# A change to a kernel

A Trainium2 kernel in Tile for eight cores. Each change is traced through the code before it is run; then its result is given, and at the end why.

## The inputs

From the reference program:

~~~python
kernel_name = 'mk_flamingo_gated_d1_seqx_r4_f24a72'
~~~

The reference program's inputs, by name, type and shape, before any split over the cores:

~~~text
x: bfloat16 [32, 128, 512]
ctx_1024: bfloat16 [32, 128, 256]
fside_BxSx2_0: bfloat16 [32, 128, 2]
g_xattn: bfloat16 [1]
g_ffn: bfloat16 [1]
L0_xattn_Wq: bfloat16 [512, 512]
L0_xattn_Wkv: bfloat16 [256, 1024]
L0_xattn_Wout: bfloat16 [512, 512]
L0_xattn_bout: bfloat16 [512]
L0_ffn_w1: bfloat16 [2048, 512]
L0_ffn_b1: bfloat16 [2048]
L0_ffn_ln_g: bfloat16 [2048]
L0_ffn_ln_b: bfloat16 [2048]
L0_ffn_w2: bfloat16 [512, 2048]
L0_ffn_b2: bfloat16 [512]
~~~

## The kernel

This version passes the check below.

~~~python
import math
from contextlib import ExitStack
import ml_dtypes
import numpy as np
import concourse.bass as bass
from concourse import mybir
from concourse.libnrt import (
    PhysicalAddress,
    get_dma_mask_from_physical,
    logical_to_physical_core_id,
)
ALU = mybir.AluOpType
ACT = mybir.ActivationFunctionType
AX = mybir.AxisListType
ET = mybir.EngineType
BF = mybir.dt.bfloat16
F32 = mybir.dt.float32
U16 = mybir.dt.uint16
MAGIC = 12582912.0
EPS = 1e-5
RE = math.sqrt(1.0 + EPS)
SAFE = 240.0**2
ALLC = ("core_a", "core_b", "hbm")
def input_shard_spec():
    return {
        "x": (ALLC, None, None),
        "ctx_1024": (ALLC, None, None),
        "fside_BxSx2_0": (ALLC, None, None),
        "L0_ffn_w1": (ALLC, None),
        "L0_ffn_w2": (None, ALLC),
    }
def _consts():
    ident = np.eye(128, dtype=np.float32)
    perm = np.zeros((128, 128), np.float32)
    blk = np.zeros((128, 4, 32), np.float32)
    small = np.zeros((128, 4), np.float32)
    fq = np.zeros((2, 128), np.float64)
    for m in range(128):
        perm[m ^ 1, m] = -1.0 if m % 2 == 0 else 1.0
        d = m % 16
        fq[d // 8, m] = 10000.0 ** (-((d % 8) // 2) / 4.0) / (2 * math.pi)
        small[m, (m % 32) // 16] = 1.0
        small[m, 2] = 1.570796
        small[m, 3] = MAGIC
        for c in range(4):
            blk[m, c, 8 * c + m // 16] = 1.0
    bf = ml_dtypes.bfloat16
    hi = fq.astype(bf)
    mid = (fq - hi.astype(np.float64)).astype(bf)
    lo = (fq - hi.astype(np.float64) - mid.astype(np.float64)).astype(bf)
    freq = np.stack([hi, mid, lo]).reshape(3, 256)
    big = np.concatenate([ident, perm, blk.reshape(128, 128)], axis=1).astype(bf)
    return big, small, freq
def kernel(tc, ins, outs):
    nc = tc.nc
    V, A, G, T, SP = nc.vector, nc.scalar, nc.gpsimd, nc.tensor, nc.sync
    big, small, freq = _consts()
    big_d = nc.inline_tensor(big, name="cbig")
    small_d = nc.inline_tensor(small, name="csmall")
    freq_d = nc.inline_tensor(freq, name="cfreq")
    out = outs[0]
    groups = [list(range(8))]
    with ExitStack() as es:
        P = es.enter_context(tc.tile_pool(name="p", bufs=1))
        W = es.enter_context(tc.tile_pool(name="w", bufs=2))
        PS = es.enter_context(tc.tile_pool(name="ps", bufs=2, space=bass.MemoryType.PSUM))
        es2 = ExitStack()
        E = es2.enter_context(tc.tile_pool(name="e", bufs=1))
        def st(shape, dt, name):
            return P.tile(shape, dt, name=name)
        def et(shape, dt, name, bufs=1):
            return E.tile(shape, dt, name=name, bufs=bufs)
        cb = st([128, 384], BF, "cb")
        cs = st([128, 4], F32, "cs")
        x_s = st([128, 4, 512], BF, "x_s")
        wo = st([128, 4, 512], BF, "wo")
        gb_b = st([128, 2048], BF, "gb_b")
        bb_b = st([128, 2048], BF, "bb_b")
        b1p = st([128, 2048], BF, "b1p")
        bout_b = st([128, 512], BF, "bout_b")
        b2_b = st([128, 512], BF, "b2_b")
        gates = st([128, 2], BF, "gates")
        fq = et([3, 256], BF, "fq")
        pos3 = et([3, 512, 2], BF, "pos3")
        ctx_s = et([128, 4, 256], BF, "ctx_s")
        wkv = et([128, 2, 1024], BF, "wkv")
        wq = et([128, 4, 512], BF, "wq")
        w1s = et([128, 2, 512], BF, "w1s")
        w2s = et([128, 4, 256], BF, "w2s")
        xv = ins["x"].rearrange("b p f -> p b f")
        SP.dma_start(out=x_s[:, 0:2, :], in_=xv[:, 0:2, :])
        A.dma_start(out=ctx_s[:], in_=ins["ctx_1024"].rearrange("b p f -> p b f"))
        SP.dma_start(out=x_s[:, 2:4, :], in_=xv[:, 2:4, :])
        A.dma_start(out=cb[:], in_=big_d[:, :])
        SP.dma_start(
            out=pos3[:].rearrange("p t a -> p (t a)"),
            in_=ins["fside_BxSx2_0"].rearrange("b s a -> (b s a)").partition_broadcast(3),
        )
        A.dma_start(out=fq[:], in_=freq_d[:, :])
        A.dma_start(out=cs[:], in_=small_d[:, :])
        SP.dma_start(out=wkv[:], in_=ins["L0_xattn_Wkv"].rearrange("(c p) f -> p c f", p=128))
        SP.dma_start(out=wq[:], in_=ins["L0_xattn_Wq"].rearrange("(c p) f -> p c f", p=128))
        SP.dma_start(out=w1s[:], in_=ins["L0_ffn_w1"].rearrange("(c p) f -> p c f", p=128))
        SP.dma_start(out=w2s[:], in_=ins["L0_ffn_w2"].rearrange("(c p) f -> p c f", p=128))
        G.dma_start(out=gates[:, 0:1], in_=ins["g_xattn"][:].partition_broadcast(128))
        G.dma_start(out=gates[:, 1:2], in_=ins["g_ffn"][:].partition_broadcast(128))
        SP.dma_start(out=bout_b[:], in_=ins["L0_xattn_bout"][:].partition_broadcast(128))
        SP.dma_start(out=wo[:], in_=ins["L0_xattn_Wout"].rearrange("(c p) f -> p c f", p=128))
        SP.dma_start(out=b2_b[:], in_=ins["L0_ffn_b2"][:].partition_broadcast(128))
        SP.dma_start(out=gb_b[:], in_=ins["L0_ffn_ln_g"][:].partition_broadcast(128))
        SP.dma_start(out=bb_b[:], in_=ins["L0_ffn_ln_b"][:].partition_broadcast(128))
        ident = cb[:, 0:128]
        perm = cb[:, 128:256]
        wup = et([128, 512], BF, "wup")
        ones_bf = st([128, 128], BF, "ones_bf")
        ones_f = st([128, 128], F32, "ones_f")
        nhalf_c = st([128, 4], F32, "nhalf_c")
        vaug = st([128, 4, 32, 17], BF, "vaug")
        tg = st([128, 2], F32, "tg")
        warm = et([128, 1], F32, "warm")
        tb1 = et([128, 512], F32, "tb1")
        tb2 = st([128, 512], F32, "tb2")
        xb = st([128, 4, 512], F32, "xb")
        ctxT = et([128, 2, 512], BF, "ctxT")
        cosT = et([128, 512], BF, "cosT")
        sinT = et([128, 512], BF, "sinT")
        k_a = et([128, 512], F32, "tk")
        d_a = et([128, 512], F32, "td")
        mv = st([128, 4, 2], F32, "mv")
        rs1 = st([128, 4], F32, "rs1")
        xT = et([128, 4, 512], BF, "xT")
        kT = st([128, 4, 512], BF, "kT")
        qT = st([128, 4, 2, 512], BF, "qT")
        nrm = st([32, 2, 4], F32, "nrm")
        wsum = st([128, 2], F32, "wsum")
        junk = et([128, 1024], BF, "junk")
        wsum_all = st([128, 8, 2], F32, "wsum_all")
        C2 = cosT[:].unsqueeze(1).to_broadcast([128, 2, 512])
        S2 = sinT[:].unsqueeze(1).to_broadcast([128, 2, 512])
        def proj(cp, lhs, rhs, nk):
            ps = PS.tile([128, 2, 512], F32, name="proj", tag="S")
            for j in range(2):
                c = 2 * cp + j
                for kc in range(nk):
                    T.matmul(ps[:, j, :], lhsT=lhs(kc, c), rhs=rhs(kc), start=(kc == 0), stop=(kc == nk - 1))
            raw = et([128, 2, 512], BF, "raw", 2)
            A.copy(raw[:], ps[:])
            sq = et([128, 2, 512], BF, "sq", 4)
            G.tensor_tensor(sq[:], raw[:], raw[:], op=ALU.mult)
            return raw, sq
        def rot(raw):
            tcos = et([128, 2, 512], BF, "tcos", 2)
            tsin = et([128, 2, 512], BF, "tsin", 2)
            V.tensor_tensor(tcos[:], raw[:], C2, op=ALU.mult)
            V.tensor_tensor(tsin[:], raw[:], S2, op=ALU.mult)
            return tcos, tsin
        def rope(cp, ts, is_q):
            for j in range(2):
                c = 2 * cp + j
                pr = PS.tile([128, 512], F32, name="prope", tag="M")
                T.matmul(pr[:], lhsT=ident, rhs=ts[0][:, j, :], start=True, stop=False)
                T.matmul(pr[:], lhsT=perm, rhs=ts[1][:, j, :], start=False, stop=True)
                if is_q:
                    A.activation(qT[:, c, 0, :], pr[:], ACT.Identity, scale=cs[:, 0:1])
                    V.tensor_scalar(qT[:, c, 1, :], pr[:], cs[:, 1:2], None, op0=ALU.mult)
                else:
                    A.copy(kT[:, c, :], pr[:])
        def norms(sqs, i):
            pn = PS.tile([32, 512], F32, name="pnrm", tag="V")
            for c in range(4):
                T.matmul(pn[:], lhsT=cb[:, 256 + 32 * c : 288 + 32 * c], rhs=sqs[c // 2][:, c % 2, :], start=(c == 0), stop=(c == 3))
            V.tensor_reduce(nrm[:, i, :], pn[:].rearrange("p (b t) -> p b t", b=4), axis=AX.X, op=ALU.max)
        def values(b):
            ps = PS.tile([128, 512], F32, name="pvv", tag="M")
            for kc in range(2):
                T.matmul(ps[:], lhsT=ctxT[:, kc, b * 128 : (b + 1) * 128], rhs=wkv[:, kc, 512:1024], start=(kc == 0), stop=(kc == 1))
            A.copy(vaug[:, b, :, 0:16], ps[:].rearrange("p (h d) -> p h d", d=16))
        def stats(b):
            s6 = et([128, 6], F32, "s6", 4)
            V.bn_stats(s6[:], x_s[:, b, :])
            V.bn_aggr(mv[:, b, :], s6[:])
        def kproj(cp):
            return proj(cp, lambda kc, c: wkv[:, kc, c * 128 : (c + 1) * 128], lambda kc: ctxT[:, kc, :], 2)
        def qproj(cp):
            return proj(cp, lambda kc, c: wq[:, kc, c * 128 : (c + 1) * 128], lambda kc: xT[:, kc, :], 4)
        with tc.manual_schedule(engines={ET.PE, ET.DVE, ET.Activation, ET.Pool}):
            V.memset(wup[:], 0.0)
            V.memset(ones_bf[:], 1.0)
            V.memset(ones_f[:], 1.0)
            V.memset(nhalf_c[:], -0.5)
            A.activation(warm[:], nhalf_c[:, 0:1], ACT.Sin)
            G.memset(vaug[:, :, :, 16:17], 1.0)
            G.memset(b1p[:], 0.0)
            SP.dma_start(out=b1p[0:1, :], in_=ins["L0_ffn_b1"][:].unsqueeze(0))
            wu = PS.tile([128, 512], F32, name="wu", tag="M")
            for _ in range(9):
                T.matmul(wu[:], lhsT=ones_bf[:], rhs=wup[:], start=True, stop=True)
            stats(0)
            stats(1)
            for b in range(4):
                tp = PS.tile([128, 2, 128], BF, name="tpc", tag="V")
                for c in range(2):
                    T.transpose(tp[:, c, :], ctx_s[:, b, c * 128 : (c + 1) * 128], ident)
                (A.copy if b % 2 == 0 else V.tensor_copy)(ctxT[:, :, b * 128 : (b + 1) * 128], tp[:])
                if b == 1:
                    stats(2)
                    stats(3)
                    V.tensor_scalar(rs1[:], mv[:, :, 1], EPS, None, op0=ALU.add)
                    G.tensor_tensor(rs1[:], rs1[:], nhalf_c[:], op=ALU.pow)
            pa = PS.tile([128, 512], F32, name="pang", tag="M")
            T.matmul(pa[:], lhsT=fq[:, 0:128], rhs=pos3[:, :, 0], start=True, stop=False)
            T.matmul(pa[:], lhsT=fq[:, 128:256], rhs=pos3[:, :, 1], start=False, stop=True)
            for _ in range(5):
                T.matmul(wu[:], lhsT=ones_bf[:], rhs=wup[:], start=True, stop=True)
            A.activation(k_a[:], pa[:], ACT.Identity, bias=cs[:, 3:4])
            V.scalar_tensor_tensor(d_a[:], k_a[:], MAGIC, pa[:], op0=ALU.subtract, op1=ALU.subtract)
            A.activation(sinT[:], d_a[:], ACT.Sin, scale=-6.283185)
            A.activation(d_a[:], d_a[:], ACT.Abs)
            A.activation(cosT[:], d_a[:], ACT.Sin, scale=-6.283185, bias=cs[:, 2:3])
            k0, sk0 = kproj(0)
            k1, sk1 = kproj(1)
            xns = []
            for b in range(4):
                xn = et([128, 512], BF, "xn", 4)
                V.tensor_scalar(xn[:], x_s[:, b, :], mv[:, b, 0:1], rs1[:, b : b + 1], op0=ALU.subtract, op1=ALU.mult)
                xns.append(xn)
            for b in range(4):
                tp = PS.tile([128, 4, 128], BF, name="tpx", tag="V")
                for c in range(4):
                    T.transpose(tp[:, c, :], xns[b][:, c * 128 : (c + 1) * 128], ident)
                V.tensor_copy(xT[:, :, b * 128 : (b + 1) * 128], tp[:])
                if b % 2:
                    values(b // 2)
            t0 = rot(k0)
            t1 = rot(k1)
            A.activation(junk[:], w2s[:].rearrange("p a b -> p (a b)"), ACT.Abs, accum_out=wsum[:, 1:2])
            V.tensor_reduce(wsum[:, 0:1], w1s[:].rearrange("p a b -> p (a b)"), axis=AX.X, op=ALU.add, apply_absolute_value=True)
            with tc.collective(replica_groups=groups, shared_outs=[wsum_all[:]], sems=1) as cc:
                (recv,) = cc.sems
                inc = cc.remote_dma_broadcast_einops(wsum_all[:], wsum[:], remote_sem=recv, repeat="R p c -> S p R c")
                cc.wait_inc(recv, inc, acquire=[wsum_all[:]])
            q0, sq0 = qproj(0)
            rope(0, t0, False)
            q1, sq1 = qproj(1)
            t0 = rot(q0)
            rope(0, t0, True)
            rope(1, t1, False)
            t1 = rot(q1)
            norms((sk0, sk1), 0)
            rope(1, t1, True)
            norms((sq0, sq1), 1)
            A.activation(tg[:], gates[:], ACT.Tanh)
            values(2)
            values(3)
            nn = st([32, 4], F32, "nn")
            viol = st([32, 4], BF, "viol")
            flag = st([1, 1], mybir.dt.int32, "flag")
            V.tensor_tensor(nn[:], nrm[:, 0, :], nrm[:, 1, :], op=ALU.mult)
            V.tensor_scalar(viol[:], nn[:], SAFE, None, op0=ALU.is_gt)
            pf = PS.tile([1, 4], F32, name="pflag", tag="V")
            T.matmul(pf[:], lhsT=ones_bf[0:32, 0:1], rhs=viol[:], start=True, stop=True)
            V.tensor_reduce(flag[:], pf[:], axis=AX.X, op=ALU.max)
            G.tensor_scalar(tb1[:], bout_b[:], tg[:, 0:1], None, op0=ALU.mult)
            for b in range(4):
                G.tensor_tensor(xb[:, b, :], x_s[:, b, :], tb1[:], op=ALU.add)
        def normalize_heads(po, at):
            for a in range(2):
                pov = po[a][:, 0:272].rearrange("p (h e) -> p h e", e=17)
                rec = W.tile([128, 16], F32, name="rec")
                V.reciprocal(rec[:], pov[:, :, 16])
                V.tensor_tensor(at[:, a], pov[:, :, 0:16], rec[:].unsqueeze(2).to_broadcast([128, 16, 16]), op=ALU.mult)
        def out_proj(at):
            tp = PS.tile([128, 4, 128], BF, name="tpa", tag="M")
            atf = at[:].rearrange("p a h d -> p (a h d)")
            for c in range(4):
                T.transpose(tp[:, c, :], atf[:, c * 128 : (c + 1) * 128], ident)
            aT = W.tile([128, 4, 128], BF, name="aT")
            V.tensor_copy(aT[:], tp[:])
            pr = PS.tile([128, 512], F32, name="pout", tag="M")
            for c in range(4):
                T.matmul(pr[:], lhsT=aT[:, c, :], rhs=wo[:, c, :], start=(c == 0), stop=(c == 3))
            return pr
        def head(c, g, par):
            return c * 8 + g * 2 + par
        rv = nc.values_load(flag[0:1, 0:1], min_val=0, max_val=128)
        with tc.If(rv != 0):
            with tc.For_i(0, 4) as bi:
                tok = bass.ds(bi * 128, 128)
                kb = W.tile([128, 4, 128], BF, name="skb", bufs=1)
                qb = W.tile([128, 4, 2, 128], BF, name="sqb", bufs=1)
                vb = W.tile([128, 32, 17], BF, name="svb", bufs=1)
                V.tensor_copy(kb[:], kT[:, :, tok])
                V.tensor_copy(qb[:], qT[:, :, :, tok])
                V.tensor_copy(vb[:], vaug[:, bass.ds(bi, 1)].rearrange("p o h e -> p (o h) e"))
                po = [PS.tile([128, 512], F32, name="po", tag="V") for _ in range(2)]
                for u in range(4):
                    cp, gp = u // 2, u % 2
                    ps = PS.tile([128, 2, 4, 128], F32, name="sQ", tag="S")
                    for cj in range(2):
                        for par in range(2):
                            for gj in range(2):
                                g, c = 2 * gp + gj, 2 * cp + cj
                                T.matmul(
                                    ps[:, gj, 2 * cj + par, :],
                                    lhsT=qb[32 * g : 32 * g + 32, c, par, :],
                                    rhs=kb[32 * g : 32 * g + 32, c, :],
                                    start=True,
                                    stop=True,
                                )
                    mx = W.tile([128, 2, 4], F32, name="smx")
                    V.tensor_reduce(mx[:], ps[:], axis=AX.X, op=ALU.max)
                    sh = W.tile([128, 2, 4, 128], F32, name="ssh", bufs=1)
                    V.tensor_tensor(sh[:], ps[:], mx[:].unsqueeze(3).to_broadcast([128, 2, 4, 128]), op=ALU.subtract)
                    pq = W.tile([128, 8, 128], BF, name="spq", bufs=1)
                    A.activation(pq[:].rearrange("p a b -> p (a b)"), sh[:].rearrange("p a b c -> p (a b c)"), ACT.Exp, scale=0.25)
                    tq = PS.tile([128, 8, 128], BF, name="stq", tag="M")
                    for i in range(8):
                        T.transpose(tq[:, i, :], pq[:, i, :], ident)
                    pt = W.tile([128, 8, 128], BF, name="spt", bufs=1)
                    V.tensor_copy(pt[:], tq[:])
                    for i in range(8):
                        h = head(2 * cp + (i % 4) // 2, 2 * gp + i // 4, i % 2)
                        T.matmul(
                            po[h // 16][:, (h % 16) * 17 : (h % 16) * 17 + 17],
                            lhsT=pt[:, i, :],
                            rhs=vb[:, h, :],
                            start=True,
                            stop=True,
                        )
                at = W.tile([128, 2, 16, 16], BF, name="at")
                normalize_heads(po, at)
                pr = out_proj(at)
                xbi = xb[:, bass.ds(bi, 1), :].rearrange("p o f -> p (o f)")
                V.scalar_tensor_tensor(xbi, pr[:], tg[:, 0:1], xbi, op0=ALU.mult, op1=ALU.add)
            V.memset(vaug[:, :, :, 0:16], 0.0)
            V.memset(qT[:], 0.0)
        ws2 = st([128, 2], F32, "ws2")
        wmean = st([128, 2], F32, "wmean")
        wm127 = st([128, 2], F32, "wm127")
        winv = st([128, 2], F32, "winv")
        w1m = et([128, 4, 256], BF, "w1m")
        w2m = et([128, 2, 512], BF, "w2m")
        w1g = st([128, 8, 1024], BF, "w1g")
        w2g = st([128, 8, 1024], BF, "w2g")
        def weights_scale():
            V.tensor_reduce(ws2[:], wsum_all[:].rearrange("p r c -> p c r"), axis=AX.X, op=ALU.add)
            pw = PS.tile([128, 2], F32, name="pw", tag="M")
            T.matmul(pw[:], lhsT=ones_f[:], rhs=ws2[:], start=True, stop=True)
            V.tensor_scalar(wmean[:], pw[:], 1.0 / 1048576.0, 1e-5, op0=ALU.mult, op1=ALU.max)
            V.reciprocal(winv[:], wmean[:])
            for op in range(2):
                for i, w in enumerate((w1s, w2s)):
                    wf = w[:].rearrange("p a b -> p (a b)")
                    if op == 0:
                        V.tensor_scalar(wf, wf, winv[:, i : i + 1], 192.0, op0=ALU.mult, op1=ALU.add)
                    else:
                        V.tensor_scalar(wf, wf, 191.0, 193.0, op0=ALU.max, op1=ALU.min)
            G.tensor_scalar(wm127[:], wmean[:], 1.0 / 127.0, None, op0=ALU.mult)
            G.tensor_tensor(wm127[:, 1:2], wm127[:, 1:2], tg[:, 1:2], op=ALU.mult)
        def weights_t():
            tp = PS.tile([128, 4, 256], BF, name="tpw1", tag="M")
            for j in range(2):
                for c in range(4):
                    T.transpose(tp[:, c, j * 128 : (j + 1) * 128], w1s[:, j, c * 128 : (c + 1) * 128], ident)
            V.tensor_scalar(w1m[:], tp[:], 192.0, None, op0=ALU.subtract)
            tp = PS.tile([128, 2, 512], BF, name="tpw2", tag="M")
            for o in range(4):
                for j in range(2):
                    T.transpose(tp[:, j, o * 128 : (o + 1) * 128], w2s[:, o, j * 128 : (j + 1) * 128], ident)
            V.tensor_scalar(w2m[:], tp[:], 192.0, None, op0=ALU.subtract)
        fin = st([128, 4, 512], BF, "fin")
        po_, at_, aT_, x2_, cx_, mv_, f2_, xq_, xqT_, x2b_, pe_ = ({} for _ in range(11))
        rec_ = {}
        h_, sm_, y_, q_, my_, df_, qt_, pm_, aw_, pz_ = ({} for _ in range(10))
        def scores(i):
            b, u = i // 4, i % 4
            tok = slice(b * 128, (b + 1) * 128)
            cp, gp = u // 2, u % 2
            ps = PS.tile([128, 2, 2, 2, 128], F32, name="sS", tag="S")
            for cj in range(2):
                c = 2 * cp + cj
                for gj in range(2):
                    g = 2 * gp + gj
                    T.matmul(
                        ps[:, gj, cj],
                        lhsT=kT[32 * g : 32 * g + 32, c, tok],
                        rhs=qT[32 * g : 32 * g + 32, c, :, tok],
                        start=True,
                        stop=True,
                    )
            pe = W.tile([128, 2, 2, 2, 128], BF, name="pexp", bufs=3)
            A.activation(pe[:].rearrange("p a b c d -> p (a b c d)"), ps[:].rearrange("p a b c d -> p (a b c d)"), ACT.Exp, scale=0.25)
            pe_[i] = pe
        def weighted(i):
            b, u = i // 4, i % 4
            cp, gp = u // 2, u % 2
            if gp == 0:
                po_[b, cp] = PS.tile([128, 512], F32, name="po", tag="V")
            for cj in range(2):
                for gj in range(2):
                    for par in range(2):
                        h = head(2 * cp + cj, 2 * gp + gj, par)
                        T.matmul(
                            po_[b, cp][:, (h % 16) * 17 : (h % 16) * 17 + 17],
                            lhsT=pe_[i][:, gj, cj, par, :],
                            rhs=vaug[:, b, h, :],
                            start=True,
                            stop=True,
                        )
        def norm_rec(b, a):
            rec_[b, a] = W.tile([128, 16], F32, name="rec3", bufs=3)
            V.reciprocal(rec_[b, a][:], po_[b, a][:, 0:272].rearrange("p (h e) -> p h e", e=17)[:, :, 16])
        def norm_at(b, a):
            if a == 0:
                at_[b] = W.tile([128, 2, 16, 16], BF, name="at")
            pov = po_[b, a][:, 0:272].rearrange("p (h e) -> p h e", e=17)
            V.tensor_tensor(at_[b][:, a], pov[:, :, 0:16], rec_[b, a][:].unsqueeze(2).to_broadcast([128, 16, 16]), op=ALU.mult)
        def heads_t(b):
            tp = PS.tile([128, 4, 128], BF, name="tpa", tag="M")
            atf = at_[b][:].rearrange("p a h d -> p (a h d)")
            for c in range(4):
                T.transpose(tp[:, c, :], atf[:, c * 128 : (c + 1) * 128], ident)
            aT_[b] = W.tile([128, 4, 128], BF, name="aT")
            A.copy(aT_[b][:], tp[:])
        def out_res(b, rec_next=None, at_next=None):
            pr = PS.tile([128, 512], F32, name="pout", tag="M")
            for c in range(4):
                T.matmul(pr[:], lhsT=aT_[b][:, c, :], rhs=wo[:, c, :], start=(c == 0), stop=(c == 3))
            x2 = x2_[b] = W.tile([128, 512], F32, name="x2")
            V.scalar_tensor_tensor(x2[:], pr[:], tg[:, 0:1], xb[:, b, :], op0=ALU.mult, op1=ALU.add)
            if rec_next is not None:
                rec_next()
            s6 = W.tile([128, 6], F32, name="s6b")
            mv2 = W.tile([128, 2], F32, name="mv2")
            V.bn_stats(s6[:], x2[:])
            if at_next is not None:
                at_next()
            V.bn_aggr(mv2[:], s6[:])
            f2 = f2_[b] = W.tile([128, 1], F32, name="f2")
            V.tensor_scalar(f2[:], mv2[:, 1:2], EPS * EPS / (1.0 + EPS), None, op0=ALU.add)
            G.tensor_tensor(f2[:], f2[:], nhalf_c[:, 0:1], op=ALU.pow)
            mv_[b] = mv2
            x2b_[b] = W.tile([128, 512], F32, name="x2b", bufs=4)
            G.tensor_tensor(x2b_[b][:], x2[:], tb2[:], op=ALU.add)
        def quant_x(b, rec_next=None, at_next=None):
            f2 = f2_[b]
            cx = W.tile([128, 512], F32, name="cx")
            cn = W.tile([128, 512], F32, name="cn")
            ap = W.tile([128, 1], F32, name="ap")
            an = W.tile([128, 1], F32, name="an")
            am = W.tile([128, 1], F32, name="am")
            V.tensor_scalar(cx[:], x2_[b][:], mv_[b][:, 0:1], -3e38, op0=ALU.subtract, op1=ALU.max, accum_out=ap[:])
            V.tensor_scalar(cn[:], x2_[b][:], mv_[b][:, 0:1], 3e38, op0=ALU.subtract, op1=ALU.min, accum_out=an[:])
            if rec_next is not None:
                rec_next()
            V.scalar_tensor_tensor(am[:], an[:], -1.0, ap[:], op0=ALU.mult, op1=ALU.max)
            mx = W.tile([128, 1], F32, name="mx")
            V.tensor_scalar(mx[:], am[:], f2[:], 1e-5 * RE, op0=ALU.mult, op1=ALU.max)
            if at_next is not None:
                at_next()
            kq = W.tile([128, 1], F32, name="kq")
            V.reciprocal(kq[:], mx[:])
            dq = W.tile([128, 1], F32, name="dq")
            V.tensor_scalar(dq[:], mx[:], wm127[:, 0:1], 1.0 / RE, op0=ALU.mult, op1=ALU.mult)
            V.tensor_scalar(kq[:], kq[:], f2[:], 127.0, op0=ALU.mult, op1=ALU.mult)
            V.tensor_scalar(cx[:], cx[:], kq[:], MAGIC, op0=ALU.mult, op1=ALU.add)
            xq = xq_[b] = W.tile([128, 512], BF, name="xq")
            V.tensor_scalar(xq[:], cx[:], MAGIC, dq[:], op0=ALU.subtract, op1=ALU.mult)
        def x_t(b):
            tp = PS.tile([128, 4, 128], BF, name="tpq", tag="M")
            for c in range(4):
                T.transpose(tp[:, c, :], xq_[b][:, c * 128 : (c + 1) * 128], ident)
            xqT_[b] = W.tile([128, 4, 128], BF, name="xqT", bufs=4)
            A.copy(xqT_[b][:], tp[:])
        def mm1(b, n2):
            pz = pz_[b, n2] = PS.tile([128, 2, 512], F32, name="pz", tag="S")
            for j in range(2):
                n = 2 * n2 + j
                T.matmul(pz[:, j, :], lhsT=ones_bf[:], rhs=b1p[:, n * 512 : (n + 1) * 512], start=True, stop=False)
                for c in range(4):
                    T.matmul(pz[:, j, :], lhsT=xqT_[b][:, c, :], rhs=w1g[:, 2 * n : 2 * n + 2, c * 256 : (c + 1) * 256], start=False, stop=(c == 3))
        def silu(b, n2):
            if n2 == 0:
                h_[b] = F.tile([128, 2048], BF, name="h")
            A.activation(h_[b][:, n2 * 1024 : (n2 + 1) * 1024], pz_[b, n2][:].rearrange("p a b -> p (a b)"), ACT.Silu)
        def gelu(b):
            h = h_[b]
            sm = sm_[b] = F.tile([128, 4], F32, name="sm")
            A.activation(h[:], h[:], ACT.Gelu, accum_out=sm[:, 0:1])
            junk = F.tile([128, 2048], BF, name="junk2", bufs=1)
            A.activation(junk[:], h[:], ACT.Square, accum_out=sm[:, 1:2])
        def ln(b):
            h, sm = h_[b], sm_[b]
            nmu = F.tile([128, 1], F32, name="nmu")
            m2 = F.tile([128, 1], F32, name="m2")
            ve = F.tile([128, 1], F32, name="ve")
            rstd = F.tile([128, 1], F32, name="rstd")
            V.tensor_scalar(nmu[:], sm[:, 0:1], -1.0 / 2048, None, op0=ALU.mult)
            V.tensor_scalar(m2[:], nmu[:], nmu[:], EPS, op0=ALU.mult, op1=ALU.subtract)
            V.scalar_tensor_tensor(ve[:], sm[:, 1:2], 1.0 / 2048, m2[:], op0=ALU.mult, op1=ALU.subtract)
            V.tensor_scalar(ve[:], ve[:], EPS, None, op0=ALU.max)
            G.tensor_tensor(rstd[:], ve[:], nhalf_c[:, 0:1], op=ALU.pow)
            y = y_[b] = F.tile([128, 2048], BF, name="y")
            V.tensor_scalar(y[:], h[:], nmu[:], rstd[:], op0=ALU.add, op1=ALU.mult)
            V.tensor_tensor(y[:], y[:], gb_b[:], op=ALU.mult)
            V.tensor_tensor(y[:], y[:], bb_b[:], op=ALU.add)
        def ymax(b):
            y = y_[b]
            aw = F.tile([128, 2048], BF, name="aw", bufs=1)
            V.tensor_scalar(aw[:].bitcast(U16), y[:].bitcast(U16), 0x7FFF, None, op0=ALU.bitwise_and)
            my_[b] = F.tile([128, 1], F32, name="my")
            V.tensor_scalar(aw[:], aw[:], 1.0, 0.0, op0=ALU.mult, op1=ALU.max, accum_out=my_[b][:])
        def quant_y(b):
            mc = F.tile([128, 1], F32, name="mc")
            V.tensor_scalar(mc[:], my_[b][:], 1e-5 * math.sqrt(EPS), 1.0 / 127.0, op0=ALU.max, op1=ALU.mult)
            S = F.tile([128, 1], F32, name="S")
            V.reciprocal(S[:], mc[:])
            q = q_[b] = F.tile([128, 2048], BF, name="q")
            V.tensor_scalar(q[:], y_[b][:], S[:], None, op0=ALU.mult)
            V.tensor_scalar(q[:], q[:], MAGIC, MAGIC, op0=ALU.add, op1=ALU.subtract)
        def y_rms(b):
            sm = sm_[b]
            junk = F.tile([128, 2048], BF, name="junk2", bufs=1)
            A.activation(junk[:], y_[b][:], ACT.Square, accum_out=sm[:, 2:3])
            rr = F.tile([128, 1], F32, name="rr")
            G.tensor_scalar(rr[:], sm[:, 2:3], 1.0 / 2048, EPS, op0=ALU.mult, op1=ALU.add)
            G.tensor_tensor(rr[:], rr[:], nhalf_c[:, 0:1], op=ALU.pow)
            df = df_[b] = F.tile([128, 1], F32, name="df")
            G.tensor_scalar(df[:], my_[b][:], rr[:], 1e-5, op0=ALU.mult, op1=ALU.max)
            G.tensor_tensor(df[:], df[:], wm127[:, 1:2], op=ALU.mult)
        def y_t(b):
            qt = qt_[b] = F.tile([128, 16, 128], BF, name="qt")
            for hf in range(2):
                tp = PS.tile([128, 8, 128], BF, name="tpy", tag="M")
                for i in range(8):
                    j = 8 * hf + i
                    T.transpose(tp[:, i, :], q_[b][:, j * 128 : (j + 1) * 128], ident)
                (A.copy if hf and b else V.tensor_copy)(qt[:, 8 * hf : 8 * hf + 8, :], tp[:])
        def mm2(b):
            pm = pm_[b] = PS.tile([128, 512], F32, name="pm", tag="V")
            for j in range(16):
                T.matmul(pm[:], lhsT=qt_[b][:, j, :], rhs=w2g[:, j // 2, (j % 2) * 512 : (j % 2) * 512 + 512], start=(j == 0), stop=(j == 15))
        def result(b):
            V.scalar_tensor_tensor(fin[:, b, :], pm_[b][:], df_[b][:], x2b_[b][:], op0=ALU.mult, op1=ALU.add)
        def send(b):
            for arm in tc.SwitchCoreId([ET.Pool, ET.SP], n=128):
                rank = arm.logical % 8
                dst = logical_to_physical_core_id(arm.logical - rank, arm.node_id_4, trn_type="TRN2")
                pa_ = PhysicalAddress.from_phys(dst, node_id=arm.node_id_4)
                if rank == 0:
                    SP.dma_start(out=out[b], in_=fin[:, b, :])
                    n_eng = 0
                    for r in range(1, 8):
                        sp = logical_to_physical_core_id(arm.logical + r, arm.node_id_4, trn_type="TRN2")
                        n_eng += bin(get_dma_mask_from_physical(sp, dst)).count("1")
                    if b == 0:
                        cc.wait_entry_barrier(synchronizes=[land[:]])
                    cc.wait_inc(cc.sems[b], n_eng, acquire=[land[:, :, b, :]])
                    SP.dma_start(
                        out=out.rearrange("(r c) p f -> c p r f", c=4)[b][:, 1:8, :],
                        in_=land[:, :, b, :],
                    )
                else:
                    sp = logical_to_physical_core_id(arm.logical, arm.node_id_4, trn_type="TRN2")
                    cc.remote_dma(
                        land[:, rank - 1, b, :],
                        fin[:, b, :],
                        remote_sem=cc.sems[b],
                        pid=pa_.pnc,
                        routing_id=pa_.rid,
                        dma_engine_mask=get_dma_mask_from_physical(sp, dst),
                    )
        def later(f, *a):
            return lambda: f(*a)
        with tc.manual_schedule(engines={ET.PE, ET.DVE, ET.Activation, ET.Pool}):
            for i in range(3):
                scores(i)
                if i:
                    weighted(i - 1)
                if i == 0:
                    weights_scale()
                    G.tensor_scalar(tb2[:], b2_b[:], tg[:, 1:2], None, op0=ALU.mult)
                if i == 2:
                    weights_t()
                    norm_rec(0, 0)
                    norm_at(0, 0)
            with tc.collective(replica_groups=groups, shared_outs=[w1g[:], w2g[:]], sems=2) as cc:
                r1, r2 = cc.sems
                i1 = cc.remote_dma_broadcast_einops(w1g[:], w1m[:].rearrange("p a b -> p (a b)"), remote_sem=r1, repeat="R p c -> S p R c")
                i2 = cc.remote_dma_broadcast_einops(w2g[:], w2m[:].rearrange("p a b -> p (a b)"), remote_sem=r2, repeat="R p c -> S p R c")
                cc.wait_inc(r1, i1, acquire=[w1g[:]])
                cc.wait_inc(r2, i2, acquire=[w2g[:]])
        es2.close()
        F = es.enter_context(tc.tile_pool(name="f", bufs=2, reuse_waits="tile"))
        land = F.tile([128, 7, 4, 512], BF, name="land", bufs=1)
        with tc.collective(replica_groups=groups, shared_outs=[land[:]], sems=4) as cc:
            with tc.manual_schedule(engines={ET.PE, ET.DVE, ET.Activation, ET.Pool}):
                for i in range(3, 16):
                    scores(i)
                    weighted(i - 1)
                    for b in reversed(range(4)):
                        d = i - 4 * b
                        if d == 2:
                            norm_rec(b, 0)
                            norm_at(b, 0)
                        if d == 4:
                            norm_rec(b, 1)
                            norm_at(b, 1)
                        if d == 5:
                            heads_t(b)
                        if d == 6:
                            out_res(b)
                        if d == 8:
                            quant_x(b)
                        if d == 12:
                            x_t(b)
                weighted(15)
                norm_rec(3, 1)
                norm_at(3, 1)
                x_t(1)
                mm1(0, 0)
                silu(0, 0)
                heads_t(3)
                out_res(3)
                quant_x(2)
                mm1(0, 1)
                silu(0, 1)
                mm1(1, 0)
                x_t(2)
                gelu(0)
                quant_x(3)
                silu(1, 0)
                mm1(1, 1)
                silu(1, 1)
                x_t(3)
                mm1(2, 0)
                silu(2, 0)
                mm1(2, 1)
                silu(2, 1)
                ln(0)
                ymax(0)
                quant_y(0)
                gelu(1)
                y_t(0)
                mm2(0)
                mm1(3, 0)
                mm1(3, 1)
                ln(1)
                y_rms(0)
                ymax(1)
                result(0)
                send(0)
                quant_y(1)
                gelu(2)
                silu(3, 0)
                silu(3, 1)
                y_t(1)
                mm2(1)
                y_rms(1)
                ln(2)
                ymax(2)
                result(1)
                send(1)
                quant_y(2)
                gelu(3)
                y_t(2)
                mm2(2)
                y_rms(2)
                ln(3)
                ymax(3)
                result(2)
                send(2)
                quant_y(3)
                y_t(3)
                y_rms(3)
                mm2(3)
                result(3)
                send(3)
~~~

## The check

Each version is built for the chip and then run in the instruction-level simulator with its race detector on. The run must end, and the outputs must be finite and agree with the reference within bounds. A version can fail by a data race, a semaphore race, a deadlock, NaN or inf, wrong values, a read of memory that it has not written, or a refusal by the build. The simulator fills memory that was never written with NaN and refuses most reads of bytes that still belong to an earlier tile. Tile gives a tile its slot at its first write; tiles of one tag take their slots in the order in which the code first writes them, while other ready work may be reordered; a deadlock over slots is found when the kernel is built.

## Change 1, to the kernel above

~~~diff
--- before.py
+++ after.py
@@ -149,8 +149,8 @@
             G.tensor_tensor(sq[:], raw[:], raw[:], op=ALU.mult)
             return raw, sq
         def rot(raw):
-            tcos = et([128, 2, 512], BF, "tcos", 2)
-            tsin = et([128, 2, 512], BF, "tsin", 2)
+            tcos = et([128, 2, 512], BF, "tcos", 3)
+            tsin = et([128, 2, 512], BF, "tsin", 3)
             V.tensor_tensor(tcos[:], raw[:], C2, op=ALU.mult)
             V.tensor_tensor(tsin[:], raw[:], S2, op=ALU.mult)
             return tcos, tsin
@@ -160,8 +160,11 @@
                 pr = PS.tile([128, 512], F32, name="prope", tag="M")
                 T.matmul(pr[:], lhsT=ident, rhs=ts[0][:, j, :], start=True, stop=False)
                 T.matmul(pr[:], lhsT=perm, rhs=ts[1][:, j, :], start=False, stop=True)
-                if is_q:
+                if is_q and j == 0:
                     A.activation(qT[:, c, 0, :], pr[:], ACT.Identity, scale=cs[:, 0:1])
+                    A.activation(qT[:, c, 1, :], pr[:], ACT.Identity, scale=cs[:, 1:2])
+                elif is_q:
+                    V.tensor_scalar(qT[:, c, 0, :], pr[:], cs[:, 0:1], None, op0=ALU.mult)
                     V.tensor_scalar(qT[:, c, 1, :], pr[:], cs[:, 1:2], None, op0=ALU.mult)
                 else:
                     A.copy(kT[:, c, :], pr[:])
@@ -243,9 +246,9 @@
             rope(0, t0, False)
             q1, sq1 = qproj(1)
             t0 = rot(q0)
-            rope(0, t0, True)
             rope(1, t1, False)
             t1 = rot(q1)
+            rope(0, t0, True)
             norms((sk0, sk1), 0)
             rope(1, t1, True)
             norms((sq0, sq1), 1)
@@ -370,8 +373,7 @@
             V.tensor_scalar(w2m[:], tp[:], 192.0, None, op0=ALU.subtract)
         fin = st([128, 4, 512], BF, "fin")
         po_, at_, aT_, x2_, cx_, mv_, f2_, xq_, xqT_, x2b_, pe_ = ({} for _ in range(11))
-        rec_ = {}
-        h_, sm_, y_, q_, my_, df_, qt_, pm_, aw_, pz_ = ({} for _ in range(10))
+        h_, sm_, y_, q_, my_, df_, qt_, pm_, t_, pz_ = ({} for _ in range(10))
         def scores(i):
             b, u = i // 4, i % 4
             tok = slice(b * 128, (b + 1) * 128)
@@ -407,14 +409,13 @@
                             start=True,
                             stop=True,
                         )
-        def norm_rec(b, a):
-            rec_[b, a] = W.tile([128, 16], F32, name="rec3", bufs=3)
-            V.reciprocal(rec_[b, a][:], po_[b, a][:, 0:272].rearrange("p (h e) -> p h e", e=17)[:, :, 16])
         def norm_at(b, a):
             if a == 0:
                 at_[b] = W.tile([128, 2, 16, 16], BF, name="at")
             pov = po_[b, a][:, 0:272].rearrange("p (h e) -> p h e", e=17)
-            V.tensor_tensor(at_[b][:, a], pov[:, :, 0:16], rec_[b, a][:].unsqueeze(2).to_broadcast([128, 16, 16]), op=ALU.mult)
+            rec = W.tile([128, 16], F32, name="rec3", bufs=3)
+            V.reciprocal(rec[:], pov[:, :, 16])
+            V.tensor_tensor(at_[b][:, a], pov[:, :, 0:16], rec[:].unsqueeze(2).to_broadcast([128, 16, 16]), op=ALU.mult)
         def heads_t(b):
             tp = PS.tile([128, 4, 128], BF, name="tpa", tag="M")
             atf = at_[b][:].rearrange("p a h d -> p (a h d)")
@@ -422,19 +423,15 @@
                 T.transpose(tp[:, c, :], atf[:, c * 128 : (c + 1) * 128], ident)
             aT_[b] = W.tile([128, 4, 128], BF, name="aT")
             A.copy(aT_[b][:], tp[:])
-        def out_res(b, rec_next=None, at_next=None):
+        def out_res(b):
             pr = PS.tile([128, 512], F32, name="pout", tag="M")
             for c in range(4):
                 T.matmul(pr[:], lhsT=aT_[b][:, c, :], rhs=wo[:, c, :], start=(c == 0), stop=(c == 3))
             x2 = x2_[b] = W.tile([128, 512], F32, name="x2")
             V.scalar_tensor_tensor(x2[:], pr[:], tg[:, 0:1], xb[:, b, :], op0=ALU.mult, op1=ALU.add)
-            if rec_next is not None:
-                rec_next()
             s6 = W.tile([128, 6], F32, name="s6b")
             mv2 = W.tile([128, 2], F32, name="mv2")
             V.bn_stats(s6[:], x2[:])
-            if at_next is not None:
-                at_next()
             V.bn_aggr(mv2[:], s6[:])
             f2 = f2_[b] = W.tile([128, 1], F32, name="f2")
             V.tensor_scalar(f2[:], mv2[:, 1:2], EPS * EPS / (1.0 + EPS), None, op0=ALU.add)
@@ -442,28 +439,24 @@
             mv_[b] = mv2
             x2b_[b] = W.tile([128, 512], F32, name="x2b", bufs=4)
             G.tensor_tensor(x2b_[b][:], x2[:], tb2[:], op=ALU.add)
-        def quant_x(b, rec_next=None, at_next=None):
+        def quant_x(b):
             f2 = f2_[b]
             cx = W.tile([128, 512], F32, name="cx")
-            cn = W.tile([128, 512], F32, name="cn")
+            cn = W.tile([128, 512], F32, name="cn", bufs=1)
             ap = W.tile([128, 1], F32, name="ap")
             an = W.tile([128, 1], F32, name="an")
             am = W.tile([128, 1], F32, name="am")
             V.tensor_scalar(cx[:], x2_[b][:], mv_[b][:, 0:1], -3e38, op0=ALU.subtract, op1=ALU.max, accum_out=ap[:])
             V.tensor_scalar(cn[:], x2_[b][:], mv_[b][:, 0:1], 3e38, op0=ALU.subtract, op1=ALU.min, accum_out=an[:])
-            if rec_next is not None:
-                rec_next()
             V.scalar_tensor_tensor(am[:], an[:], -1.0, ap[:], op0=ALU.mult, op1=ALU.max)
             mx = W.tile([128, 1], F32, name="mx")
             V.tensor_scalar(mx[:], am[:], f2[:], 1e-5 * RE, op0=ALU.mult, op1=ALU.max)
-            if at_next is not None:
-                at_next()
             kq = W.tile([128, 1], F32, name="kq")
             V.reciprocal(kq[:], mx[:])
             dq = W.tile([128, 1], F32, name="dq")
-            V.tensor_scalar(dq[:], mx[:], wm127[:, 0:1], 1.0 / RE, op0=ALU.mult, op1=ALU.mult)
+            G.tensor_scalar(dq[:], mx[:], wm127[:, 0:1], 1.0 / RE, op0=ALU.mult, op1=ALU.mult)
             V.tensor_scalar(kq[:], kq[:], f2[:], 127.0, op0=ALU.mult, op1=ALU.mult)
-            V.tensor_scalar(cx[:], cx[:], kq[:], MAGIC, op0=ALU.mult, op1=ALU.add)
+            A.activation(cx[:], cx[:], ACT.Identity, scale=kq[:], bias=cs[:, 3:4])
             xq = xq_[b] = W.tile([128, 512], BF, name="xq")
             V.tensor_scalar(xq[:], cx[:], MAGIC, dq[:], op0=ALU.subtract, op1=ALU.mult)
         def x_t(b):
@@ -483,12 +476,27 @@
             if n2 == 0:
                 h_[b] = F.tile([128, 2048], BF, name="h")
             A.activation(h_[b][:, n2 * 1024 : (n2 + 1) * 1024], pz_[b, n2][:].rearrange("p a b -> p (a b)"), ACT.Silu)
-        def gelu(b):
+        def tanh(b, n2):
+            t_[b, n2] = F.tile([128, 1024], F32, name="th", bufs=1)
+            A.activation(t_[b, n2][:], pz_[b, n2][:].rearrange("p a b -> p (a b)"), ACT.Tanh, scale=0.5)
+        def silu_t(b, n2):
+            if n2 == 0:
+                h_[b] = F.tile([128, 2048], BF, name="h")
+            V.scalar_tensor_tensor(
+                h_[b][:, n2 * 1024 : (n2 + 1) * 1024],
+                t_[b, n2][:],
+                1.0,
+                pz_[b, n2][:].rearrange("p a b -> p (a b)"),
+                op0=ALU.add,
+                op1=ALU.mult,
+            )
+        def gelu(b, scale=1.0):
             h = h_[b]
-            sm = sm_[b] = F.tile([128, 4], F32, name="sm")
-            A.activation(h[:], h[:], ACT.Gelu, accum_out=sm[:, 0:1])
+            sm_[b] = F.tile([128, 4], F32, name="sm")
+            A.activation(h[:], h[:], ACT.Gelu, scale=scale, accum_out=sm_[b][:, 0:1])
+        def h_sq(b):
             junk = F.tile([128, 2048], BF, name="junk2", bufs=1)
-            A.activation(junk[:], h[:], ACT.Square, accum_out=sm[:, 1:2])
+            A.activation(junk[:], h_[b][:], ACT.Square, accum_out=sm_[b][:, 1:2])
         def ln(b):
             h, sm = h_[b], sm_[b]
             nmu = F.tile([128, 1], F32, name="nmu")
@@ -515,15 +523,30 @@
             V.tensor_scalar(mc[:], my_[b][:], 1e-5 * math.sqrt(EPS), 1.0 / 127.0, op0=ALU.max, op1=ALU.mult)
             S = F.tile([128, 1], F32, name="S")
             V.reciprocal(S[:], mc[:])
-            q = q_[b] = F.tile([128, 2048], BF, name="q")
+            q = q_[b] = F.tile([128, 2048], BF, name="q", bufs=1)
             V.tensor_scalar(q[:], y_[b][:], S[:], None, op0=ALU.mult)
             V.tensor_scalar(q[:], q[:], MAGIC, MAGIC, op0=ALU.add, op1=ALU.subtract)
-        def y_rms(b):
+        def y_rms(b, on_act):
             sm = sm_[b]
-            junk = F.tile([128, 2048], BF, name="junk2", bufs=1)
-            A.activation(junk[:], y_[b][:], ACT.Square, accum_out=sm[:, 2:3])
+            if on_act:
+                junk = F.tile([128, 2048], BF, name="junk2", bufs=1)
+                A.activation(junk[:], y_[b][:], ACT.Square, accum_out=sm[:, 2:3])
+                ysum = sm[:, 2:3]
+            else:
+                y2 = F.tile([128, 1024], F32, name="y2", bufs=1)
+                for j in range(4):
+                    yj = y_[b][:, j * 512 : (j + 1) * 512]
+                    dst = y2[:, 0:512] if j == 0 else y2[:, 512:1024]
+                    G.tensor_tensor(dst, yj, yj, op=ALU.mult)
+                    if j:
+                        G.tensor_tensor(y2[:, 0:512], y2[:, 0:512], dst, op=ALU.add)
+                n = 256
+                while n:
+                    G.tensor_tensor(y2[:, 0:n], y2[:, 0:n], y2[:, n : 2 * n], op=ALU.add)
+                    n //= 2
+                ysum = y2[:, 0:1]
             rr = F.tile([128, 1], F32, name="rr")
-            G.tensor_scalar(rr[:], sm[:, 2:3], 1.0 / 2048, EPS, op0=ALU.mult, op1=ALU.add)
+            G.tensor_scalar(rr[:], ysum, 1.0 / 2048, EPS, op0=ALU.mult, op1=ALU.add)
             G.tensor_tensor(rr[:], rr[:], nhalf_c[:, 0:1], op=ALU.pow)
             df = df_[b] = F.tile([128, 1], F32, name="df")
             G.tensor_scalar(df[:], my_[b][:], rr[:], 1e-5, op0=ALU.mult, op1=ALU.max)
@@ -582,7 +605,6 @@
                     G.tensor_scalar(tb2[:], b2_b[:], tg[:, 1:2], None, op0=ALU.mult)
                 if i == 2:
                     weights_t()
-                    norm_rec(0, 0)
                     norm_at(0, 0)
             with tc.collective(replica_groups=groups, shared_outs=[w1g[:], w2g[:]], sems=2) as cc:
                 r1, r2 = cc.sems
@@ -598,13 +620,13 @@
                 for i in range(3, 16):
                     scores(i)
                     weighted(i - 1)
+                    if i in (13, 14):
+                        tanh(0, i - 13)
                     for b in reversed(range(4)):
                         d = i - 4 * b
                         if d == 2:
-                            norm_rec(b, 0)
                             norm_at(b, 0)
                         if d == 4:
-                            norm_rec(b, 1)
                             norm_at(b, 1)
                         if d == 5:
                             heads_t(b)
@@ -612,67 +634,71 @@
                             out_res(b)
                         if d == 8:
                             quant_x(b)
-                        if d == 12:
+                        if d == 11:
                             x_t(b)
+                    if i in (12, 13):
+                        mm1(0, i - 12)
+                    if i in (14, 15):
+                        silu_t(0, i - 14)
                 weighted(15)
-                norm_rec(3, 1)
                 norm_at(3, 1)
-                x_t(1)
-                mm1(0, 0)
-                silu(0, 0)
                 heads_t(3)
+                mm1(1, 0)
+                gelu(0, 0.5)
                 out_res(3)
                 quant_x(2)
-                mm1(0, 1)
-                silu(0, 1)
-                mm1(1, 0)
+                h_sq(0)
+                mm1(1, 1)
+                tanh(1, 0)
+                silu_t(1, 0)
                 x_t(2)
-                gelu(0)
+                ln(0)
+                tanh(1, 1)
                 quant_x(3)
-                silu(1, 0)
-                mm1(1, 1)
-                silu(1, 1)
+                silu_t(1, 1)
+                mm1(2, 0)
                 x_t(3)
-                mm1(2, 0)
-                silu(2, 0)
-                mm1(2, 1)
-                silu(2, 1)
-                ln(0)
+                gelu(1, 0.5)
                 ymax(0)
                 quant_y(0)
-                gelu(1)
+                h_sq(1)
+                mm1(2, 1)
+                silu(2, 0)
+                silu(2, 1)
+                mm1(3, 0)
+                mm1(3, 1)
+                silu(3, 0)
+                silu(3, 1)
+                y_rms(0, False)
+                ln(1)
                 y_t(0)
                 mm2(0)
-                mm1(3, 0)
-                mm1(3, 1)
-                ln(1)
-                y_rms(0)
                 ymax(1)
+                quant_y(1)
+                gelu(2)
+                h_sq(2)
+                y_rms(1, False)
                 result(0)
                 send(0)
-                quant_y(1)
-                gelu(2)
-                silu(3, 0)
-                silu(3, 1)
                 y_t(1)
+                gelu(3)
+                h_sq(3)
                 mm2(1)
-                y_rms(1)
                 ln(2)
                 ymax(2)
                 result(1)
                 send(1)
                 quant_y(2)
-                gelu(3)
+                y_rms(2, True)
                 y_t(2)
                 mm2(2)
-                y_rms(2)
                 ln(3)
                 ymax(3)
                 result(2)
                 send(2)
                 quant_y(3)
                 y_t(3)
-                y_rms(3)
+                y_rms(3, True)
                 mm2(3)
                 result(3)
                 send(3)
~~~

### Trace

**1. The hunks, in order.**
- `rot`: tags `tcos` and `tsin` go from 2 to 3 slots.
- `rope`: for queries, ACT writes both parities of `qT` when `j == 0`, DVE when `j == 1`.
- First section: `rope(0, t0, True)` moves below `rope(1, t1, False)` and `t1 = rot(q1)`.
- `norm_rec` is folded into `norm_at`; `rec_` goes and `aw_` becomes `t_`.
- `out_res` and `quant_x` lose their callbacks; `cn` has 1 slot, `dq` moves to Pool, the scaling of `cx` to ACT.
- New `tanh` (tag `th`, 1 slot, 4 KiB) and `silu_t`; `gelu` is split into `gelu` and `h_sq`.
- `q` has 1 slot; `y_rms` gets a Pool path with tile `y2`.
- Loop 3..15 gains `tanh(0, ·)`, `mm1(0, ·)` and `silu_t(0, ·)`, and `x_t` moves to `d == 11`. The tail is reordered.

**2. `tcos` and `tsin`.** First writes run k0, k1, q0, q1 into three slots. The fourth takes k0's slot, whose last reader is `rope(0, t0, False)`, written before `rot(q0)`. At `rope(0, t0, True)`, `t0` is still q0's pair, and `t1` is rebound to q1 only after `rope(1, t1, False)`. Each call therefore reads the pair it means.

**3. `qT`.** Both parities are written for each `c`: `j == 0` by two `A.activation` calls, `j == 1` by two `V.tensor_scalar` calls. ACT and DVE both read PSUM, and `cs[:, 0:1]` and `cs[:, 1:2]` are fp32 SBUF columns. Only one engine reads each `pr` bank. Values are unchanged.

**4. Arithmetic.** `silu_t` computes `(tanh(z/2) + 1) * z`, which is 2·silu(z). Does the factor 2 reach the output? `gelu(0, 0.5)` and `gelu(1, 0.5)` scale by 0.5 before Gelu; blocks 2 and 3 use `silu` and scale 1. It cancels. For `cx`, `A.activation(cx[:], cx[:], ACT.Identity, scale=kq[:], bias=cs[:, 3:4])` has MAGIC as its bias column. By the Trainium skill's ScalarE page, scale and bias are one fp32 fused multiply-add, so the rounding trick survives.

**5. Pool operands.** `dq` reads `mx` and `wm127`, both SBUF. In `y_rms`, `y2` is SBUF: `j = 0` fills columns 0..511, `j = 1..3` fill 512..1023 and add. The halving starts at n = 256 and ends at n = 1, reading only written columns. `ysum` is column 0. No operand lies in PSUM.

**6. Names and order of `th`.** `tanh(0,0)` at i = 13 writes `t_[0, 0]`; `silu_t(0,0)` reads it at i = 14. `tanh(0,1)`, earlier in the text of i = 14, wants the only `th` slot, so it waits for that DVE read. `silu_t(0,0)` needs `tanh(0,0)`, not `tanh(0,1)`. This alone gives a wait from ACT to DVE and no cycle. What DVE must finish before `silu_t(0,0)` is the next matter.

**7. Slots of tag `S`.** `PS` has `bufs=2`. An `S` tile holds 1024 fp32, 4096 bytes, two banks, so two slots take 4 of the 8 banks; `M` and `V` take 2 each. Both `scores` and `mm1` draw on `S`. The trips by hand:
- i = 3 to 11: only `scores` uses `S`; each slot comes back when its Exp has read it.
- i = 12: `scores(12)` takes one slot, say S0. After the `b` loop, `mm1(0,0)` takes S1 once Exp 11 has released it. `x_t(0)` ran at i = 11, so `xqT_[0]` exists.
- i = 13: `scores(13)` takes S0 after Exp 12. `tanh(0,0)` reads S1, but `silu_t(0,0)` must read it too, so S1 stays held. `mm1(0,1)` then takes S0 after Exp 13.
- i = 14: `scores(14)` finds S1 held by `pz_[0, 0]` and S0 held by `pz_[0, 1]`. The earliest release is that of S1, after `silu_t(0,0)`. S0 comes back only after `silu_t(0,1)` at i = 15.

**8. Can `silu_t(0,0)` run while `scores(14)` waits?** The DVE order at i = 14 follows from the `b` loop. For b = 3, d = 2, so `norm_at(3, 0)`. For b = 2, d = 6, so `out_res(2)`. b = 1 and b = 0 give d = 10 and 14, nothing. Only then comes `silu_t(0, i - 14)`.

`norm_at(3, 0)` reads `po_[3, 0]`, including column 16 of all 16 heads. Those heads come from `weighted(12)` (u = 0, gp = 0) and `weighted(13)` (u = 1, gp = 1), both with cp = 0. `weighted(13)` is the call `weighted(i - 1)` at i = 14, on PE directly after `scores(i)`.

The section stands in `tc.manual_schedule(engines={ET.PE, ET.DVE, ET.Activation, ET.Pool})`, which by its name and arguments keeps the written order on PE and DVE. The cycle is then:
- PE: `scores(14)` waits for an `S` slot, hence for `silu_t(0,0)`.
- DVE: `silu_t(0,0)` stands behind `norm_at(3, 0)`.
- `norm_at(3, 0)` waits for `weighted(13)`.
- PE: `weighted(13)` stands behind `scores(14)`.

**9. Is there a way out of the cycle?** `scores(14)` consists of PE matmuls whose first one needs the slot, so no part of it avoids the wait. `pz_[0, 0]` cannot be released by `tanh(0,0)`, since `silu_t` names it as a PSUM operand. `mm1(0,1)` cannot fall after `scores(14)`: it is first in the tag's write order and on PE. Only DVE running `silu_t(0,0)` ahead of `norm_at(3, 0)` would break the cycle, against the manual order. The body of `manual_schedule` is not printed, and that is the remaining doubt.

**10. Remaining places.** In the tail, `tanh(1,1)` follows `silu_t(1,0)` and `silu_t(1,1)` precedes `mm1(2,0)`, so `th` and `S` turn over cleanly there. `mm1(3,0)` and `mm1(3,1)` come after both `silu(2, ·)`. `quant_y(1)` reuses the one `q` slot after `y_t(0)` has read it, and `quant_y(2)` comes after `y_t(1)`. `y_rms` precedes `result` for every block. In pool `F`, `th` and `y2` add 8 KiB while `q` gives back 4 KiB; the other pools' totals are not needed for a finding.

**11. Weighing.** The arithmetic, operands and names hold. The one fault is the slot cycle at i = 14 between PE and DVE, independent of timing once the written order is kept on both. The forecast is a deadlock, most likely reported by the build as one over slots of tag `S`.

Verdict before the run: it deadlocks (chance of passing: 10 in 100).

### Result

The version deadlocked.

~~~text
concourse.bass_interp.DeadlockException: Deadlock detected!
Tile sS_1008 (needed by I-1009, InstMatmult from kernel.py::386) is waiting for a slot of tag 'S' of pool 'ps' (bufs=2); all of that tag's slots are held by pz_961, pz_997.
If the tiles on a line above must be live at the same time, raise bufs= for their tag or give some of them another tag.
Core 0, ins I-1010, InstMatmult from kernel.py::386 deadlocked waiting for instruction I-1009, InstMatmult from kernel.py::386 to start in instruction I-1010
Core 0, ins I-1011, InstMatmult from kernel.py::386 deadlocked waiting for instruction I-1009, InstMatmult from kernel.py::386 to start in instruction I-1011
Core 0, ins I-1014, InstActivation from kernel.py::394 deadlocked waiting for instruction I-1011, InstMatmult from kernel.py::386 to complete in instruction I-1014
Core 0, ins I-1014, InstActivation from kernel.py::394 deadlocked waiting for instruction I-1010, InstMatmult from kernel.py::386 to complete in instruction I-1014
Core 0, ins I-1014, InstActivation from kernel.py::394 deadlocked waiting for instruction I-1009, InstMatmult 
~~~

## Trying a fix

Steps 7 and 8 found this fault: waiting tile `sS_1008` is `scores(14)`'s; holders `pz_961` and `pz_997` are `pz_[0, 0]` and `pz_[0, 1]`. The release by `silu_t(0, 0)` must precede `scores(14)` and `norm_at(3, 0)`. The message is cut after I-1009.

~~~diff
--- before.py
+++ after.py
@@ -619,4 +619,6 @@
             with tc.manual_schedule(engines={ET.PE, ET.DVE, ET.Activation, ET.Pool}):
                 for i in range(3, 16):
+                    if i in (14, 15):
+                        silu_t(0, i - 14)
                     scores(i)
                     weighted(i - 1)
@@ -639,6 +641,4 @@
                     if i in (12, 13):
                         mm1(0, i - 12)
-                    if i in (14, 15):
-                        silu_t(0, i - 14)
                 weighted(15)
                 norm_at(3, 1)
~~~

`silu_t(0, 0)` now needs only `tanh(0, 0)` from trip 13, so `scores(14)` gets a slot. `silu_t(0, 1)` likewise follows `tanh(0, 1)`. In the tail, `silu(3, 0)` waits for `ln(1)` over an `h` slot without a cycle. Pools `p`, `w` and `f` total about 206 KiB of about 208 usable, and the numerical bounds are a risk. A pass is likely. Chance of passing: 85 in 100.

The patched version passed the check.

The run confirms the cure: `scores(14)` gets its slot, though the patched version was not run on a chip. The "must precede" holds only while `mm1(0, 1)` stays at i = 13; issued after `scores(14)`, it would leave that tile a slot. `norm_at(3, 0)` and `out_res(2)` now stand behind `silu_t(0, 0)` on DVE. Moving `silu_t(0, 1)` leaves DVE's order at i = 15 as it was; no run tested that move alone.

## Why change 1 failed

The rule comes from the message and the code: a slot stays taken until its tile's last reader has run, and under a manual order, when a new tile finds no slot free, the reader that frees one must not stand, on its engine, behind work that needs the waiting instruction or anything that the waiting engine runs after it. Before the change, trips 3 to 15 drew on tag `S` through `scores` alone, each slot freed by its Exp on ACT, and `mm1` began only after `weighted(15)`. In those trips no DVE instruction read an `S` tile.

On a chip. The build stops while the instructions are being ordered, so no program exists and nothing reaches a chip.

The trace in hindsight. The forecast was right. Steps 7 and 8 decided it.

One claim in step 9 is too narrow: DVE running `silu_t(0,0)` early is not the only reordering that breaks the cycle. PE running `weighted(13)` and the matmuls of `out_res(2)` ahead of `scores(14)` would break it too, equally against the written order.

Step 8 only mentions `out_res(2)` and leaves it out of the cycle. Its PE matmuls also follow `scores(14)`, and its DVE reads precede `silu_t(0,0)`, so it closes the same cycle a second time.

Step 9 left a doubt over the unprinted body of `manual_schedule`. The message settles that the written order held well enough for the cycle to stand. The places closed in step 10 are unchanged in the patched version, which passed.

To carry over. When a second kind of tile is interleaved on a shared tag under a manual order, run each trip by hand: count the slots held at every new tile, and where none is free check that the reader which frees one does not stand, on its engine, behind work that needs the waiting instruction or anything that the waiting engine runs after it.
